# A change to a kernel

A Trainium2 kernel in raw Bass. Each change is traced through the code before it is run; then its result is given, and at the end why.

## The inputs

The reference program's inputs, by name, type and shape:

~~~text
L0_attn_hidden_states: float32 [4, 512, 256]
L0_attn_Wq: float32 [256, 256]
L0_attn_bq: float32 [256]
L0_attn_Wk: float32 [256, 64]
L0_attn_bk: float32 [64]
L0_attn_Wv: float32 [256, 64]
L0_attn_bv: float32 [64]
L0_attn_Wo: float32 [256, 256]
L0_attn_bo: float32 [256]
L0_ffn_ln_w: float32 [256]
L0_ffn_ff_ln_w: float32 [256]
L0_ffn_wq: float32 [256, 2048]
L0_ffn_wk: float32 [256, 512]
L0_ffn_wv: float32 [256, 512]
L0_ffn_wo: float32 [2048, 256]
L0_ffn_wg: float32 [256, 16]
L0_ffn_w1: float32 [16, 256, 256]
L0_ffn_w3: float32 [16, 256, 256]
L0_ffn_w2: float32 [16, 256, 256]
L1_attn_q_kernel: float32 [256, 2048]
L1_attn_k_kernel: float32 [256, 512]
L1_attn_v_kernel: float32 [256, 512]
L1_attn_out_kernel: float32 [2048, 256]
L1_ffn_in_gamma: float32 [256]
L1_ffn_in_beta: float32 [256]
L1_ffn_agg_w: float32 [256, 256]
L1_ffn_agg_b: float32 [256]
L1_ffn_pn_gamma: float32 [256]
L1_ffn_pn_beta: float32 [256]
L1_ffn_d1_w: float32 [256, 1024]
L1_ffn_d1_b: float32 [1024]
L1_ffn_d2_w: float32 [1024, 256]
L1_ffn_d2_b: float32 [256]
L1_ffn_bc_w: float32 [256, 256]
L1_ffn_bc_b: float32 [256]
L1_ffn_gate_w: float32 [256, 256]
L1_ffn_gate_b: float32 [256]
L1_ffn_out_gamma: float32 [256]
L1_ffn_out_beta: float32 [256]
~~~

## The kernel

This version passes the check below. Parts that the changes do not touch are left out, as marked.

~~~python
import itertools
import numpy as np
import concourse.bass as bass
from concourse import mybir
from contextlib import ExitStack
P = 128
B, S, D = 4, 512, 256
T = S // P
NT = B * T
KC = D // P
E, TOPK, H = 16, 4, 256
HC = H // P
KV = 4
# ... lines 14 to 18 left out
QW = 512
KW = 128
# ... lines 21 to 43 left out
        self.sem, self.n = sem, 0
    def up(self, by=1):
        self.n += by
        return (self, self.n)
# ... lines 48 to 52 left out
    def wait_ge(self, *values):
        flat, most = list(values), {}
        while flat:
            v = flat.pop()
            if isinstance(v, list):
                flat.extend(v)
            elif v is not None and v[1] > max(self.met.get(v[0], 0), most.get(v[0], 0)):
                most[v[0]] = v[1]
        for count, value in most.items():
            self.eng.wait_ge(count.sem, value)
            self.met[count] = value
class Own:
    def __init__(self, made):
        self.made, self.n = made, 0
    def turn(self):
        self.n += 1
        return (self.made, self.n - 1)
# ... lines 70 to 73 left out
        self.before, self.full, self.free = (bank.empty, bank.uses - 1), (bank.filled, bank.uses), (bank.empty, bank.uses)
# ... lines 75 to 80 left out
    def take(self):
        self.n += 1
        return Use(self.banks[(self.n - 1) % len(self.banks)])
class Slot:
    def __init__(self, ap, after):
        self.ap, self.after, self.users = ap, after, []
class Ring:
    def __init__(self, aps):
        self.slots, self.n = [Slot(a, []) for a in aps], 0
    def take(self):
        i = self.n % len(self.slots)
        self.slots[i] = Slot(self.slots[i].ap, self.slots[i].users)
        self.n += 1
        return self.slots[i]
class Step:
    def __init__(self, kind, of=None):
        self.kind, self.of = kind, of
# ... lines 98 to 103 left out
def cols(c0, n):
    return slice(c0, c0 + n)
class Plan:
    def __init__(self, nc, io, out, ctx):
        self.nc, self.io, self.out, self.ctx = nc, io, out, ctx
        self.order = []
        self.scalar_made, self.vector_made, self.pool_made = (self.count(n) for n in ("scalar_made", "vector_made", "pool_made"))
        banks = [ctx.enter_context(nc.psum_tensor(f"bank{i}", [P, BANK], F32)) for i in range(8)]
# ... lines 112 to 114 left out
        self.ident = top("ident", [P, P])
# ... lines 116 to 123 left out
        self.earlier, self.every = top("earlier", [P, P], BF16), top("every", [P, P], BF16)
# ... lines 125 to 136 left out
        def sb(name, shape, dt=F32):
            return stack.enter_context(self.nc.sbuf_tensor(f"{prefix}_{name}", shape, dt, side=side))
        return sb
    def step(self, kind, of=None):
        s = Step(kind, of)
        self.order.append(s)
        return s
# ... lines 144 to 146 left out
        s.made = [self.pool_made.up() for _ in range(2)]
# ... lines 148 to 160 left out
        s.after = [(b.empty, b.uses) for b in self.banks]
# ... lines 162 to 169 left out
        s.count, s.after = self.stage_loaded[i], slot.after
        slot.loaded = s.count.up(16 * len(pieces))
        return slot
    def split(self, slot, width, hi, lo, after=None, view=lambda a: a):
        s = self.step("split")
        s.raw, s.hi, s.lo, s.loaded, s.after = view(slot.ap[:, 0:width]), hi, lo, slot.loaded, after
        s.hi_made, s.lo_made = self.scalar_made.up(), self.pool_made.up()
        slot.users.append(s.lo_made)
        return s.lo_made
    def norm_buffers(self, sb, name, parts=P, tiles=T):
# ... lines 180 to 187 left out
        s.norm, s.tiles, s.eps, s.ready, s.after = norm, tiles, eps, ready, norm.read
# ... lines 189 to 193 left out
    def feature_major(self, srcs, ready, ring, hi, lo, scale=None, scale_ready=None, after=None):
        made, turned = [], []
# ... lines 196 to 206 left out
    def attention(self, ph, wide, roomy, ahead):
        nc, io = self.nc, self.io
        stack = ExitStack()
        sb = self.allocator(stack, f"p{ph}", ("left", "right")[ph % 2])
        A = Phase()
        A.wide = wide
        A.hd = hd = 128 if wide else 64
        A.nk = nk = KW // hd
# ... lines 215 to 217 left out
        A.scale = 1.0 / float(np.sqrt(hd))
# ... lines 219 to 232 left out
        A.n_all = sb("n_tiles", [P, 4 * D])
# ... lines 234 to 236 left out
        A.w_hi, A.w_lo = (sb(f"w_{s}", [P, 2, KC * WQKV], F32R) for s in ("hi", "lo"))
        A.o_hi, A.o_lo = (sb(f"o_{s}", [P, 2, KV * D], F32R) for s in ("hi", "lo"))
        A.cs, A.sn = sb("cos", [P, T, hd]), sb("sin", [P, T, hd])
        A.lnw = sb("lnw", [P, KC])
        A.mask = sb("mask", [P, 2 * P if wide else S], BF16)
# ... lines 242 to 244 left out
        s.after, s.count = fence, self.count(f"p{ph}_const")
        s.cos, s.sin = (io["rope1_cos"], io["rope1_sin"]) if wide else (io["rope0_cos"], io["rope0_sin"])
        s.norm_w = None if wide else io["L0_ffn_ln_w"]
        A.const = s.count.up(32 if wide else 48)
        s.zeroed, A.masked = self.pool_made.up(), self.pool_made.up()
        if wide:
            A.masked = self.pool_made.up()
        w_ready, o_ready, w_used, o_used = {}, {}, {}, {}
# ... lines 253 to 260 left out
            self.fence()
        A.aT_hi, A.aT_lo = (sb(f"aT_{s}", [P, B, KC, S], F32R) for s in ("hi", "lo"))
        rope_a = Ring([sb(f"rope_a{i}", [P, QW + KW])[:, :] for i in range(2)])
        rope_b = Ring([sb(f"rope_b{i}", [P, QW + KW])[:, :] for i in range(1)])
        tm = Ring([sb(f"tm{i}", [P, QW + nk * P])[:, :] for i in range(2)])
        v_sb = Ring([sb(f"v{i}", [P, T, KW])[:, :, :] for i in range(3)])
        q_st = Ring([sb(f"q{i}", [P, 8, P], F32R)[:, :, :] for i in range(5)])
# ... lines 268 to 274 stand in the diff
        n_tile = Ring([A.n_all[:, i * D:(i + 1) * D] for i in range(4)])
        if wide:
            sring, tring, wring = (Banks(self.banks[i:j]) for i, j in ((0, 2), (2, 4), (4, 8)))
        else:
            sring, tring = Banks(self.banks[0:4]), Banks(self.banks[4:8])
            wring = tring
        aT_ready, r2_read = {}, [None]
# ... lines 282 to 309 left out
        def prepare(c, b, unit):
# ... lines 311 to 315 left out
            rotated = {}
# ... lines 317 to 321 left out
        def products_of(c, b, unit, t, rotated):
            s = self.step("q_product", A)
            s.c, s.b, s.t, s.use, s.ready = c, b, t, wring.take(), [aT_ready[b], w_ready[c]]
            qb = s.use
            yield
            s = self.step("q_rotate", A)
            s.c, s.b, s.t, s.qb, s.kb, s.ready = c, b, t, qb, wring.take(), [aT_ready[b], w_ready[c]]
# ... lines 329 to 350 stand in the diff
            s.use, s.q = wring.take(), q_st.take()
            s.hi_made = self.scalar_made.up()
            yield
            k = self.step("k_turn", A)
            k.t, k.tm, k.q, k.q_use, k.q_hi = t, s.tm, s.q, s.use, s.hi_made
            k.use, k.k, k.hi_made = wring.take(), unit.k, self.scalar_made.up()
            s.tm.users.append(k.use.full)
            yield
            lo = self.step("k_low", A)
# ... lines 360 to 385 left out
        def exponentials():
            for sc in waiting:
                s = self.step("exp", A)
                s.o, s.j, s.use, s.prob, s.max_made = sc.o, sc.j, sc.use, sc.prob, sc.max_made
                sc.o.exps.append(sc.use.free)
            waiting.clear()
        def normalise(o):
            s = self.step("normalise", A)
            s.o, s.exps = o, o.exps
            s.inverted = self.vector_made.up()
# ... lines 396 to 401 stand in the diff
            if kt == o.nkt - 1:
                for pr in o.probs:
                    pr.users.append(s.use.full)
            o.prT.append(s.prT)
# ... lines 406 to 428 stand in the diff
            s.i = o.b * T + o.t
            s.res_ready = self.res_ready[s.i]
            self.res_ready[s.i] = s.use.free
            if not wide and o.c == NU - 1:
                done.append(s.i)
                if o.t % 2 or o.b == B - 1 and o.t == 2:
                    routing.append(self.route(self.routed, list(done), wring, 0 if (o.b, o.t) == (B - 1, T - 1) else 3))
                    done.clear()
# ... lines 437 to 445 left out
        made = Phase()
# ... lines 447 to 449 left out
        prev = settled = full = None
        pend = []
        for n_u, (c, b) in enumerate(units):
            unit = made
# ... lines 454 to 473 left out
            if not wide and (c, b) == (NU - 1, 0):
                self.routed = self.router(ph, A.rows, A.n_all, [x.users for x in n_tile.slots] + [self.sorted_clear], self.sorted_clear)
            for t, g in steps:
                if (t, g) == steps[-1] and c == 0 and b + 2 < B:
                    next(normed[b + 2])
                cur = group(c, b, unit, t, g)
                nturn = prev.nkt if prev else 0
# ... lines 481 to 491 stand in the diff
                    project_out(settled)
                    settled = None
                beside()
                if not wide:
                    scores(cur, 2, 3)
                for kt in range(0, min(2, nturn)):
                    turn(prev, kt)
# ... lines 499 to 504 stand in the diff
                    weighed = None
                for kt in range(2, nturn):
                    turn(prev, kt)
                exponentials()
                if wide:
                    scores(cur, 3)
                    exponentials()
                beside()
                settled = weighed
                pend = pend + [prev] if prev else []
                full = None
                if prev and prev.g == nk - 1:
                    full, pend = pend, []
                if g == nk - 1:
                    unit.q[t].users.append(cur.scored)
                prev = cur
            unit.k.users.append(cur.scored)
            for _ in back:
# ... lines 523 to 534 stand in the diff
        s = self.step("blank", A)
        s.zeroed, A.blanked = self.pool_made.up(), self.vector_made.up()
        s.after = self.tables_made
        A.blank_count = self.count(f"p{ph}_blanked")
    def clear(self, A, e):
        s = self.step("clear", A)
        s.e, s.after = e, self.sorted_read
# ... lines 542 to 561 left out
        s.count, s.after, s.tables = self.count(f"p{ph}_lnw"), w_free, self.tables_made
# ... lines 563 to 569 left out
        R.free = w_free
# ... lines 571 to 579 left out
        s.tiles, s.ready, s.after = tiles, [self.res_ready[i] for i in tiles], R.read.norm
# ... lines 581 to 593 left out
        s.n, s.padded, s.after = n, padded, R.read.norm
# ... lines 595 to 601 left out
        s.slots, s.ready, s.use = slots, made, ring.take()
        turn = s.use
        yield
        s = self.step("route_turned", R)
        s.n, s.use, s.hT = n, turn, R.hT.take()
# ... lines 607 to 609 left out
        s.n, s.hT, s.ready, s.use = n, hT, turn.free, ring.take()
# ... lines 611 to 614 left out
        s.n, s.use, s.after = n, logits, R.read.small
# ... lines 616 to 622 left out
        s.n, s.ready, s.use = n, picked, ring.take()
# ... lines 624 to 626 left out
        s.n, s.use, s.counted, s.slots, s.exped, s.place = n, ranks, R.counted, slots, exped, R.place.take()
# ... lines 628 to 630 left out
        s.inverted, s.placed = self.vector_made.up(), self.vector_made.up()
        s.gated = [self.vector_made.up() for _ in tiles]
        R.counted, R.read.small = s.use.free, [s.placed, s.use.free]
        ready = [s.placed, s.gated]
        yield
        s = self.step("route_send", R)
        s.slots, s.place, s.ready, s.clear = slots, place, ready, R.clear
# ... lines 638 to 649 left out
        sb = self.allocator(stack, f"p{ph}", ("left", "right")[ph % 2])
        yield
        A = Phase()
        R = self.routed
        fence = self.fence()
        A.w = sb("w", [P, E, EW])
        A.jump = sb("jump", [P, TOPK * TOPK - 1])
        A.upto = sb("upto", [P, E, E])
        A.day = sb("day", [P, 2])
        A.start = sb("start", [P, 2, E])
        A.iota = sb("iota", [P, 2 + 2 * E + TOPK * TOPK - 1], I32)
# ... lines 661 to 666 left out
        A.gate = sb("gate", [P, LATER])
        A.pick = sb("pick", [P, E])
        A.over = sb("over", [P, E, TOPK * TOPK - 1])
        A.cnt, A.ov, A.end, A.beg, A.lo, A.inn, A.w1 = (sb(n, [P, E]) for n in ("cnt", "ov", "end", "beg", "lo", "inn", "w1"))
        A.cum = sb("cum", [P, E, E])
        A.three, A.sums, A.list = sb("three", [P, 3, E]), sb("sums", [P, 3]), sb("list", [P, 2])
        A.li = sb("li", [1, 2 * P], I32)
        A.which = sb("which", [P, LATER + 1, E], BF16)
        A.one = sb("one", [P, LATER + 1, E])
        A.xin = sb("xin", [P, NT, D])
        upring, turnring, yring = Banks(self.banks[0:2]), Banks(self.banks[2:6]), Banks(self.banks[6:8])
        A.w_count = [self.count(f"p{ph}_w{e}") for e in range(E)]
# ... lines 679 to 681 left out
        s.after = fence
        s.upto = [self.pool_made.up() for _ in range(2)]
        s.iotas = [self.pool_made.up() for _ in range(5)]
        A.tables = [self.vector_made.up() for _ in range(3)]
# ... lines 686 to 737 left out
        A.add_count, A.added = [self.count(f"p{ph}_add{i}") for i in range(2)], [list(R.all_saved), list(self.saved)]
# ... lines 739 to 781 left out
    def small_attention(self, ph, ahead):
        io = self.io
        stack = ExitStack()
        sb = self.allocator(stack, f"p{ph}", ("left", "right")[ph % 2])
        A = Phase()
# ... lines 787 to 789 left out
        A.w_hi, A.w_lo = (sb(f"w_{s}", [P, KC, WW], F32R) for s in ("hi", "lo"))
        A.b_raw, A.sign, A.fill = sb("b_raw", [2, QK]), sb("sign", [2, 1]), sb("fill", [2, S])
        A.b_hi, A.b_st, A.ones = sb("b_hi", [2, QK], F32R), sb("b_st", [2, QK], F32R), sb("ones", [2, S], F32R)
        A.bv, A.bo = sb("bv", [P, KD]), sb("bo", [P, D])
# ... lines 794 to 800 left out
        s.after, s.count = self.boundary, self.count(f"p{ph}_const")
# ... lines 802 to 812 left out
        s.parts = [(lambda a, f=to: f(a[:, :]), lambda a, f=x: f(a[:, :])) for to, x in (by_group(0, D), by_group(D, KD))]
# ... lines 814 to 819 left out
        A.q_st = [sb(f"q_st{i}", [P, SKV, S], F32R) for i in range(2)]
        A.k_st = [sb(f"k_st{i}", [P, SKV, S], F32R) for i in range(2)]
        v_aug = Ring([sb(f"v_aug{i}", [P, T, SKV, VR])[:, :, :, :] for i in range(2)])
        s = self.step("small_ones", A)
        s.after, s.ones, s.count = fence, ones, self.count(f"p{ph}_ones")
# ... lines 825 to 833 left out
        prT = Ring([sb(f"prT{i}", [P, S])[:, :] for i in range(12)])
# ... lines 835 to 837 left out
        oT_hi, oT_lo = (Ring([sb(f"oT_{s}{i}", [P, KC, S], F32R)[:, :, :] for i in range(1)]) for s in ("hi", "lo"))
        norms = [self.norm_buffers(sb, f"ln{b}") for b in range(B)]
        n_tile = Ring([sb(f"n_tile{i}", [P, D])[:, :] for i in range(4)])
        sring, tring = Banks(self.banks[0:3]), Banks(self.banks[3:6])
        oring, wring, first_ring = Banks(self.banks[6:7]), Banks(self.banks[7:8]), Banks(self.banks[3:6] + self.banks[7:8])
# ... lines 843 to 954 left out
        def attend(b, qt):
# ... lines 956 to 958 left out
            def value(kv, kt, exps, ob, half):
# ... lines 960 to 966 left out
                weighed = s.use.full if kt == T - 1 else self.values_weighed.up()
# ... lines 968 to 982 left out
            for g in range(2):
                kv = qt * 2 + g
                ob = []
                for kt in range(T):
                    exps = []
# ... lines 988 to 999 left out
        def tail(b):
            oh, ol = oT_hi.take(), oT_lo.take()
            otm = o_tm_of[b]
            o_ready, turned = [], None
# ... lines 1004 to 1052 left out
    def thought(self, ph, final, roomy, ahead):
# ... lines 1054 to 1090 left out
        wring, cring = Banks(self.banks[0:6]), Banks(self.banks[6:8])
# ... lines 1092 to 1106 left out
        def gates(b):
            layer_norm(norm, [b * T + t for t in range(T - 1)])
            yield
            hi, lo = uT_hi.take(), uT_lo.take()
# ... lines 1111 to 1246 left out
def tensor_program(pe, plan):
    w = Gate(pe)
    ident = plan.ident
    experts_at = {e: e * EW for e in range(E)}
    w.wait_ge(plan.constants_made)
    for s in plan.order:
# ... lines 1253 to 1255 left out
        elif s.kind == "feature":
            w.wait_ge(s.use.before)
# ... lines 1258 to 1261 left out
        elif s.kind in ("q_product", "q_rotate"):
# ... lines 1263 to 1266 left out
            w.wait_ge(use.before, *s.ready)
            for k in range(KC):
                hi, lo = A.aT_hi[:, s.b, k, tok], A.aT_lo[:, s.b, k, tok]
# ... lines 1270 to 1273 left out
        elif s.kind == "q_turn":
            w.wait_ge(s.use.before, s.ready)
# ... lines 1276 to 1278 left out
        elif s.kind == "k_turn":
            w.wait_ge(s.use.before)
# ... lines 1281 to 1283 left out
        elif s.kind == "scores":
# ... lines 1285 to 1288 left out
            w.wait_ge(*(h.use.before for h in s.heads), *s.ready)
# ... lines 1290 to 1295 left out
                        ins.then_inc(h.use.full[0].sem)
        elif s.kind == "turn":
            o = s.o
            w.wait_ge(s.use.before)
            for j in range(KV):
                w.wait_ge(o.norms[j])
                ins = pe.transpose(s.use.ap[:, j * P:(j + 1) * P], o.probs[j].ap[:, s.kt * P:(s.kt + 1) * P], ident[:, :])
# ... lines 1303 to 1308 stand in the diff
                    w.wait_ge(o.prT_made[kt], o.u.v_made[o.t])
                    ins = pe.matmul(s.use.ap[cols(o.g * A.hd, A.hd), :], o.u.v.ap[:, o.k0 + kt, cols(o.g * A.hd, A.hd)],
                                    o.prT[kt].ap, start=kt == 0, stop=kt == first.nkt - 1)
            ins.then_inc(s.use.full[0].sem)
        elif s.kind == "project_out":
            c = s.o.c
            ohi = A.o_hi[:, c % 2, :].rearrange("p (j n) -> p j n", j=KV)
            olo = A.o_lo[:, c % 2, :].rearrange("p (j n) -> p j n", j=KV)
            out = s.use.ap[:, 0:D]
            w.wait_ge(s.use.before, *s.ready)
            for j in range(KV):
                hi, lo = s.hi.ap[:, cols(j * P, P)], s.lo.ap[:, cols(j * P, P)]
# ... lines 1321 to 1324 left out
        elif s.kind == "small_product":
            part, out = cols(s.c0, s.width), s.use.ap[0:s.width, :]
            w.wait_ge(s.use.before, *s.ready)
# ... lines 1328 to 1334 left out
        elif s.kind == "small_values":
            tok, part, out = cols(s.t * P, P), cols(D + KD, KD), s.use.ap[:, s.t * KD:(s.t + 1) * KD]
            w.wait_ge(s.use.before)
# ... lines 1338 to 1343 left out
        elif s.kind == "maximum":
            w.wait_ge(s.use.before, *s.ready)
# ... lines 1346 to 1348 left out
        elif s.kind == "store_maxima":
            w.wait_ge(s.use.before, s.lo, s.hi)
# ... lines 1351 to 1353 left out
        elif s.kind == "attend":
            rows = cols(s.r * RT, ROWS + 2)
            w.wait_ge(s.use.before, s.ready)
            pe.matmul(s.use.ap, A.k_st[s.b % 2][rows, s.kv, cols(s.kt * P, P)], A.q_st[s.b % 2][rows, s.kv, :],
                      start=True, stop=True).then_inc(s.use.full[0].sem)
        elif s.kind == "value":
            w.wait_ge(s.use.before, A.zeroed, *s.v_ready)
# ... lines 1361 to 1441 left out
        elif s.kind == "list_spread":
            w.wait_ge(s.turned.before, s.counted[-1])
# ... lines 1444 to 1446 left out
            for i, use in enumerate(s.uses):
                w.wait_ge(use.before, s.whiched)
# ... lines 1449 to 1451 left out
        elif s.kind == "block_turn":
            o = s.o
            w.wait_ge(o.turned.before, o.loaded)
# ... lines 1455 to 1457 left out
        elif s.kind == "block_up":
            o, k = s.o, s.half
            at = experts_at[o.i]
            w.wait_ge(o.up.before, o.turned.free, s.w_ready)
# ... lines 1462 to 1469 left out
        elif s.kind == "block_aturn":
            o = s.o
            w.wait_ge(o.at.before, o.up.free)
# ... lines 1473 to 1475 left out
        elif s.kind == "block_down":
            o = s.o
            at = experts_at[o.i]
            w.wait_ge(o.down.before, o.at.free)
# ... lines 1480 to 1483 left out
def scalar_program(act, plan):
    w = Gate(act)
    made = plan.scalar_made.sem
    for s in plan.order:
# ... lines 1488 to 1490 left out
        elif s.kind == "split":
            w.wait_ge(s.loaded, s.after)
            act.activation(s.hi, s.raw, ACT.Copy).then_inc(made)
        elif s.kind == "feature":
            w.wait_ge(s.use.full, *s.after)
            act.activation(s.hi, s.use.ap, ACT.Copy, scale=s.scale).then_inc(made)
        elif s.kind == "normed":
            for t, i in enumerate(s.tiles):
# ... lines 1499 to 1506 stand in the diff
        elif s.kind == "k_turn":
            w.wait_ge(s.use.full, s.k.after)
            act.activation(s.k.ap[:, 0, 0:A.nk, cols(s.t * P, P)], s.use.ap[:, 0:A.nk * P].rearrange("p (g n) -> p g n", g=A.nk),
                           ACT.Copy, scale=A.scale).then_inc(made)
        elif s.kind == "exp":
            sm, j = s.o.sm.ap, s.j
            w.wait_ge(s.max_made, s.prob.after, s.o.sm.after)
            act.activation(s.prob.ap[:, 0:s.o.w], s.use.ap[:, 0:s.o.w], ACT.Exp, bias=sm[:, 0, j:j + 1], scale=-1.0,
                           accum_out=sm[:, 1, j:j + 1]).then_inc(s.use.free[0].sem)
# ... lines 1516 to 1524 stand in the diff
            for out, x in s.parts:
                act.activation(out(A.b_hi), x(A.b_raw), ACT.Copy).then_inc(made)
        elif s.kind == "small_parts":
            r = slice(0, s.width)
            w.wait_ge(s.use.full, s.pp.after)
            act.activation(s.pp.ap[r, 0, :], s.use.ap[r, :], ACT.Copy, scale=s.sc).then_inc(made)
        elif s.kind == "store_maxima":
            w.wait_ge(s.use.full, s.after)
            act.activation(A.nm_p[s.qt % 2][:, :], s.use.ap[0:16, :], ACT.Copy).then_inc(s.use.free[0].sem)
# ... lines 1534 to 1536 left out
        elif s.kind == "value" and s.o:
            w.wait_ge(s.use.full, s.o.after)
            act.activation(s.o.ap, s.use.ap, ACT.Copy).then_inc(s.use.free[0].sem)
        elif s.kind == "thought_columns":
            w.wait_ge(s.use.full, s.after)
            act.activation(A.tT[:, :, :], s.use.ap[:, 0:KC * B].rearrange("p (k b) -> p k b", k=KC),
                           ACT.Copy).then_inc(s.use.free[0].sem)
# ... lines 1544 to 1550 left out
        elif s.kind == "broadcast":
            w.wait_ge(s.use.full)
            act.activation(A.bcast[:, s.b, :], s.use.ap[:, 0:D], ACT.Copy).then_inc(s.use.free[0].sem)
# ... lines 1554 to 1559 left out
        elif s.kind == "route_turned":
            n = s.n * D
            w.wait_ge(s.use.full, s.hT.after)
            act.activation(s.hT.ap[:, 0:n], s.use.ap[:, 0:n], ACT.Copy).then_inc(s.use.free[0].sem)
# ... lines 1564 to 1566 left out
        elif s.kind == "list_spread":
            for i, use in enumerate(s.uses):
                n = (LATER + 1) // 2
                w.wait_ge(use.full)
                act.activation(A.one[:, i * n:(i + 1) * n, :].rearrange("p d e -> p (d e)"), use.ap,
                               ACT.Copy).then_inc(use.free[0].sem)
        elif s.kind == "block_turn":
            o = s.o
            w.wait_ge(o.turned.full, o.hT.after)
            act.activation(o.hT.ap, o.turned.ap[:, 0:D], ACT.Copy).then_inc(o.turned.free[0].sem)
# ... lines 1577 to 1580 left out
def vector_program(dve, plan):
# ... lines 1582 to 1584 left out
    for s in plan.order:
# ... lines 1586 to 1599 left out
        elif s.kind == "feature":
            w.wait_ge(s.hi_made, *s.after)
            dve.scalar_tensor_tensor(s.lo, s.use.ap, s.scale, s.hi.bitcast(F32), ALU.mult, ALU.subtract).then_inc(s.use.free[0].sem)
        elif s.kind == "normed":
            n = s.norm
            w.wait_ge(s.rooted, s.r2_read)
            dve.tensor_tensor(A.r2[:, :], n.mv[:, :, 1], n.rs[:, :], ALU.mult).then_inc(made)
            w.wait_ge(s.squared[0])
            dve.tensor_tensor(n.ve[:, :], A.r2[:, :], n.rs[:, :], ALU.mult).then_inc(made)
            w.wait_ge(s.squared[1])
            dve.tensor_scalar(n.ve[:, :], n.ve[:, :], RMS_EPS, None, ALU.add).then_inc(made)
            for t, i in enumerate(s.tiles):
                w.wait_ge(s.saved, s.ready[t])
                dve.tensor_scalar(res[:, i, :], res[:, i, :], n.mv[:, t, 0:1], n.rs[:, t:t + 1],
                                  ALU.subtract, ALU.mult).then_inc(made)
        elif s.kind == "normed_wide":
            n = s.norm
            for t, i in enumerate(s.tiles):
                w.wait_ge(s.rooted, s.ready[t], s.slots[t].after)
                dve.tensor_scalar(s.slots[t].ap, res[:, i, :], n.mv[:, t, 0:1], n.rs[:, t:t + 1],
                                  ALU.subtract, ALU.mult).then_inc(made)
        elif s.kind in ("q_rotate", "k_rotate"):
            hd, hf = A.hd, A.hd // 2
            use, width, at = (s.qb, QW, 0) if s.kind == "q_rotate" else (s.kb, KW, QW)
            heads = width // hd
            x = use.ap[:, 0:width].rearrange("p (h d) -> p h d", d=hd)
            a = s.ra.ap[:, at:at + width].rearrange("p (h d) -> p h d", d=hd)
            b = s.rb.ap[:, at:at + width].rearrange("p (h d) -> p h d", d=hd)
            c_all = A.cs[:, s.t, 0:hd].unsqueeze(1).to_broadcast([P, heads, hd])
# ... lines 1629 to 1639 stand in the diff
            dve.tensor_tensor(s.q.ap[:, 4:8, :], x, s.q.ap[:, 0:4, :].bitcast(F32), ALU.subtract).then_inc(s.q_use.free[0].sem)
        elif s.kind == "k_low":
            tok = cols(s.t * P, P)
            w.wait_ge(s.hi_made, s.k.after)
            dve.scalar_tensor_tensor(s.k.ap[:, 1, 0:A.nk, tok], s.use.ap[:, 0:A.nk * P].rearrange("p (g n) -> p g n", g=A.nk),
                                     A.scale, s.k.ap[:, 0, 0:A.nk, tok].bitcast(F32),
                                     ALU.mult, ALU.subtract).then_inc(s.use.free[0].sem)
        elif s.kind == "scores":
            o = s.o
            w.wait_ge(A.masked)
            for h in s.heads:
                x = h.use.ap[:, 0:o.w]
                w.wait_ge(h.use.full, o.sm.after)
                dve.tensor_tensor_reduce(x, x, A.mask[:, A.mask.shape[1] - o.w:], -1.0, FAR, ALU.add, ALU.min,
                                         o.sm.ap[:, 0, h.j:h.j + 1]).then_inc(made)
        elif s.kind == "normalise":
            o = s.o
            w.wait_ge(*s.exps)
            dve.reciprocal(o.sm.ap[:, 2, :], o.sm.ap[:, 1, :]).then_inc(made)
            w.wait_ge(s.inverted)
# ... lines 1660 to 1665 stand in the diff
        elif s.kind == "project_out":
            w.wait_ge(s.use.full, s.res_ready)
            dve.tensor_tensor(res[:, s.i, :], s.use.ap[:, 0:D], res[:, s.i, :], ALU.add).then_inc(s.use.free[0].sem)
        elif s.kind == "small_normed":
            n, t = s.norm, s.t
            w.wait_ge(s.rooted, s.ready, s.slot.after)
            dve.tensor_scalar(s.slot.ap, res[:, s.i, :], n.mv[:, t, 0:1], n.rs[:, t:t + 1],
                              ALU.subtract, ALU.mult).then_inc(made)
        elif s.kind == "small_bias":
            for made_hi, (out, x) in zip(s.rounded, s.parts):
                w.wait_ge(made_hi, s.signed, s.loaded)
                dve.scalar_tensor_tensor(out(A.b_st), out(A.b_hi).bitcast(F32), A.sign[:, 0:1], x(A.b_raw), ALU.mult, ALU.add).then_inc(made)
        elif s.kind == "small_parts":
            r = slice(0, s.width)
            w.wait_ge(s.hi_made)
            dve.scalar_tensor_tensor(s.pp.ap[r, 1, :], s.use.ap[r, :], s.sc, s.pp.ap[r, 0, :].bitcast(F32),
                                     ALU.mult, ALU.subtract).then_inc(s.use.free[0].sem)
# ... lines 1683 to 1692 left out
        elif s.kind == "store_maxima":
# ... lines 1694 to 1698 left out
            dve.tensor_tensor(two[:, :, :, 1, :], x, A.nm_hi[:, :, :, :].bitcast(F32), ALU.subtract).then_inc(made)
        elif s.kind == "finish":
# ... lines 1701 to 1703 left out
            dve.reciprocal(rr, view[:, :, :, SD]).then_inc(made)
            w.wait_ge(s.inverted)
            dve.tensor_tensor(dst, view[:, :, :, 0:SD], rr.unsqueeze(3).to_broadcast([P, T, KV, SD]), ALU.mult).then_inc(s.use.free[0].sem)
# ... lines 1707 to 1709 left out
        elif s.kind == "thought_normed":
            n = s.norm
            for t, i in enumerate(s.tiles):
                w.wait_ge(s.rooted, s.ready[t])
                dve.tensor_scalar(A.u[:, i, :], res[:, i, :], n.mv[:, t, 0:1], n.rs[:, t:t + 1],
                                  ALU.subtract, ALU.mult).then_inc(made)
# ... lines 1716 to 1718 left out
        elif s.kind == "thought_ln":
            n = s.norm
            w.wait_ge(s.loaded, s.aggregated)
            dve.scalar_tensor_tensor(s.dst, s.src, n.mv[:, 0, 0:1], s.gamma[:, :], ALU.subtract, ALU.mult).then_inc(made)
# ... lines 1723 to 1828 left out
            def step():
                t = next(done)
                return t
# ... lines 1832 to 1893 left out
def pool_program(pool, plan):
    w = Gate(pool)
    made = plan.pool_made.sem
    own = Own(plan.pool_made)
    for s in plan.order:
# ... lines 1899 to 1901 left out
        elif s.kind == "constants":
            w.wait_ge(own.turn())
            pool.memset(plan.ident[:, :], 0.0).then_inc(made)
            w.wait_ge(s.zeroed)
            w.wait_ge(own.turn())
            pool.affine_select(out=plan.ident[:, :], in_=plan.ident[:, :], compare_op=ALU.not_equal, fill=1.0, base=0,
                               pattern=[[-1, P]], channel_multiplier=1).then_inc(made)
            w.wait_ge(own.turn())
            pool.memset(plan.half[:, :], -0.5).then_inc(made)
            w.wait_ge(own.turn())
            pool.memset(plan.every[:, :], 1.0).then_inc(made)
            w.wait_ge(own.turn())
            pool.memset(plan.earlier[:, :], 1.0).then_inc(made)
            w.wait_ge(own.turn())
            pool.affine_select(out=plan.earlier[:, :], in_=plan.earlier[:, :], compare_op=ALU.is_gt, fill=0.0, base=0,
                               pattern=[[1, P]], channel_multiplier=-1).then_inc(made)
            w.wait_ge(own.turn())
            pool.iota(plan.row_ids[:, :], [[CAP, E]], 1, 0).then_inc(made)
            w.wait_ge(own.turn())
            pool.iota(plan.token[:, :], [[P, NT + 1]], 0, 1).then_inc(made)
        elif s.kind == "split":
            w.wait_ge(s.hi_made)
            w.wait_ge(own.turn())
            pool.tensor_tensor(s.lo, s.raw, s.hi.bitcast(F32), ALU.subtract).then_inc(made)
        elif s.kind == "statistics":
            n = s.norm
            w.wait_ge(s.padded)
            w.wait_ge(own.turn())
            pool.tensor_tensor(n.rs[:, :], n.ve[:, :], plan.half[0:n.p, 0:n.n], ALU.pow).then_inc(made)
        elif s.kind == "attention_constants":
            w.wait_ge(own.turn())
            pool.memset(A.mask[:, :], 0.0).then_inc(made)
            w.wait_ge(s.zeroed)
            w.wait_ge(own.turn())
# ... lines 1936 to 1938 left out
            if A.wide:
                w.wait_ge(own.turn())
                pool.affine_select(out=A.mask[:, :P], in_=A.mask[:, :P], compare_op=ALU.is_ge, fill=NEG, base=0,
                                   pattern=[[1, P]], channel_multiplier=-1).then_inc(made)
        elif s.kind == "normed":
            w.wait_ge(s.squared[2])
            w.wait_ge(own.turn())
            pool.tensor_tensor(A.r2[:, :], s.norm.ve[:, :], plan.half[:, 0:T], ALU.pow).then_inc(made)
        elif s.kind == "k_rotate":
            nk, hd = A.nk, A.hd
            w.wait_ge(s.qb.free, s.tm.after)
            w.wait_ge(own.turn())
            pool.tensor_tensor(s.tm.ap[:, 0:QW], s.ra.ap[:, 0:QW], s.rb.ap[:, 0:QW], ALU.add).then_inc(made)
# ... lines 1952 to 1960 stand in the diff
            w.wait_ge(own.turn())
            pool.memset(A.sign[:, :], -1.0).then_inc(made)
            w.wait_ge(own.turn())
            pool.memset(A.sign[0:1, :], 0.0).then_inc(made)
        elif s.kind == "small_fills":
            for i, v in enumerate(s.v_aug):
                w.wait_ge(own.turn())
                pool.memset(v, 0.0).then_inc(made)
                w.wait_ge(s.v_zeroed[i])
                w.wait_ge(own.turn())
                pool.memset(v[:, :, :, SD], 1.0).then_inc(made)
            w.wait_ge(own.turn())
# ... lines 1973 to 1979 left out
        elif s.kind == "small_out":
            w.wait_ge(s.use.free, s.const)
            w.wait_ge(own.turn())
            pool.tensor_tensor(plan.res[:, s.i, :], plan.res[:, s.i, :], A.bo[:, :], ALU.add).then_inc(made)
        elif s.kind == "thought_constants":
            w.wait_ge(own.turn())
            pool.memset(A.sel[:, :, :], 0.0).then_inc(made)
            w.wait_ge(s.zeroed)
            w.wait_ge(own.turn())
            pool.affine_select(out=A.sel[:, :, :], in_=A.sel[:, :, :], compare_op=ALU.not_equal, fill=1.0, base=0,
                               pattern=[[-1, B], [0, P]], channel_multiplier=1).then_inc(made)
        elif s.kind == "gate_bias":
            w.wait_ge(*s.ready)
            for i in s.tiles:
                w.wait_ge(own.turn())
                pool.tensor_tensor(plan.res[:, i, :], plan.res[:, i, :], A.ob[:, :], ALU.add).then_inc(made)
        elif s.kind == "weight":
            w.wait_ge(*s.ready)
            for i in range(s.b * T, (s.b + 1) * T):
                w.wait_ge(own.turn())
                pool.tensor_tensor(A.gt[:, i, :], A.gt[:, i, :], A.bcast[:, s.b, :], ALU.mult).then_inc(made)
        elif s.kind == "blank":
            w.wait_ge(own.turn())
# ... lines 2003 to 2005 left out
        elif s.kind == "route_root":
            n = s.n
            w.wait_ge(s.padded, s.after, own.turn())
# ... lines 2009 to 2194 left out
~~~

## The check

Each version is built for the chip and then run in the instruction-level simulator with its race detector on. The run must end, and the outputs must be finite and agree with the reference within bounds. A version can fail by a data race, a semaphore race, a deadlock, NaN or inf, wrong values, a read of memory that it has not written, or a refusal by the build. The simulator fills memory that was never written with NaN and refuses most reads of bytes that still belong to an earlier tile.

## Change 1, to the kernel above

~~~diff
--- before.py
+++ after.py
@@ -268,7 +268,10 @@
         k_st = Ring([sb(f"k{i}", [P, 2, 2, S], F32R)[:, :, :, :] for i in range(2)])
         prob = Ring([sb(f"prob{i}", [P, S])[:, :] for i in range(8)])
         prT = Ring([sb(f"prT{i}", [P, KV * P])[:, :] for i in range(8)])
-        oT_hi, oT_lo = (Ring([sb(f"oT_{s}{i}", [P, KV * P], F32R)[:, :] for i in range(2)]) for s in ("hi", "lo"))
+        oT_hi, oT_lo = (Ring([sb(f"oT_{s}{i}", [P, KV * P], F32R)[:, :] for i in range(2 if wide else 1)]) for s in ("hi", "lo"))
+        if not wide:
+            oT = Ring([sb("oT", [P, KV * P])[:, :]])
+            inverse = Ring([sb(f"inverse{i}", [P, nk, KV])[:, :, :] for i in range(3)])
         small = Ring([sb(f"small{i}", [P, 3, KV])[:, :, :] for i in range(3)])
         norm = self.norm_buffers(sb, "ln")
         A.r2 = sb("rms", [P, T])
@@ -329,22 +332,18 @@
             s.ra, s.rb, s.tm = rope_a.take(), rope_b.take(), tm.take()
             kb = s.kb
             w_used[c] = kb.full
+            v = self.step("v_copy", A)
+            v.t, v.kb, v.v, v.made = t, kb, unit.v, self.scalar_made.up()
+            unit.v_made.append(v.made)
             yield
             k = self.step("k_rotate", A)
-            k.t, k.kb, k.qb, k.ra, k.rb, k.tm = t, kb, qb, s.ra, s.rb, s.tm
-            k.rotated = self.vector_made.up()
+            k.t, k.kb, k.qb, k.ra, k.rb, k.tm, k.v_made = t, kb, qb, s.ra, s.rb, s.tm, v.made
             k.q_sum, k.k_sum = self.pool_made.up(), self.pool_made.up()
             s.ra.users.append(k.k_sum)
             s.rb.users.append(k.k_sum)
             rotated[t] = s.tm, k.k_sum
-            if wide:
-                yield
-            v = self.step("v_copy", A)
-            v.t, v.kb, v.v, v.rotated = t, kb, unit.v, k.rotated
-            unit.v_made.append(kb.free)
             yield
-            if not wide:
-                yield
+            yield
         def turned_of(unit, t, rotated):
             s = self.step("q_turn", A)
             s.tm, s.ready = rotated
@@ -396,6 +395,17 @@
             o.norms = [self.vector_made.up() for _ in range(KV)]
             o.sm.users.append(o.norms[-1])
             o.prT, o.prT_made = [], []
+        def invert(o):
+            s = self.step("invert", A)
+            if o.g == 0:
+                o.inverse = inverse.take()
+            else:
+                o.inverse = pend[-1].inverse
+            s.o, s.exps, s.inverse = o, o.exps, o.inverse
+            o.inverted = self.vector_made.up()
+            o.sm.users.append(o.inverted)
+            o.norms = o.exps
+            o.prT, o.prT_made = [], []
         def turn(o, kt):
             s = self.step("turn", A)
             s.o, s.kt, s.use, s.prT = o, kt, tring.take(), prT.take()
@@ -406,23 +416,41 @@
             o.prT_made.append(s.use.free)
         def weigh(os):
             s = self.step("weigh", A)
-            s.os, s.use, s.hi, s.lo = os, wring.take(), oT_hi.take(), oT_lo.take()
-            s.hi_made = self.scalar_made.up()
+            s.os, s.spread = os, None
+            if not wide:
+                s.spread, s.inverse, s.inverted = wring.take(), os[0].inverse, [o.inverted for o in os]
+                s.inverse.users.append(s.spread.full)
+            s.use = wring.take()
+            if wide:
+                s.hi, s.lo, s.hi_made = oT_hi.take(), oT_lo.take(), self.scalar_made.up()
             for o in os:
                 for x in o.prT:
                     x.users.append(s.use.full)
                 if o.g == nk - 1 and o.t == T - 1:
                     o.u.v.users.append(s.use.full)
             return s
+        def divide(wd):
+            s = self.step("divide", A)
+            s.use, s.spread = wd.use, wd.spread
+            s.x = wd.x = oT.take()
         def low_parts(wd):
-            s = self.step("low_parts", A)
-            s.use, s.hi, s.lo, s.hi_made = wd.use, wd.hi, wd.lo, wd.hi_made
+            if wide:
+                s = self.step("low_parts", A)
+                s.use, s.hi, s.lo, s.hi_made = wd.use, wd.hi, wd.lo, wd.hi_made
+                wd.made = wd.use.free
+            else:
+                s = self.step("parts", A)
+                s.x, s.divided = wd.x, wd.spread.free
+                s.hi, s.lo = wd.hi, wd.lo = oT_hi.take(), oT_lo.take()
+                s.hi_made, s.lo_made = self.scalar_made.up(), self.pool_made.up()
+                wd.x.users.append(s.lo_made)
+                wd.made = s.lo_made
             return wd
         def project_out(wd):
             o = wd.os[0]
             s = self.step("project_out", A)
             s.o, s.hi, s.lo, s.use = o, wd.hi, wd.lo, wring.take()
-            s.ready = [wd.use.free, o_ready[o.c]]
+            s.ready = [wd.made, o_ready[o.c]]
             wd.hi.users.append(s.use.full)
             wd.lo.users.append(s.use.full)
             o_used[o.c] = s.use.full
@@ -481,11 +509,11 @@
                 scores(cur, *((0,) if wide else (0, 1)))
                 weighed = weigh(full) if full else None
                 if prev:
-                    normalise(prev)
+                    (normalise if wide else invert)(prev)
                 beside()
                 exponentials()
                 if weighed:
-                    weighed = low_parts(weighed)
+                    (low_parts if wide else divide)(weighed)
                 if wide:
                     scores(cur, 1)
                 if settled:
@@ -499,6 +527,8 @@
                 exponentials()
                 if wide:
                     scores(cur, 2)
+                elif weighed:
+                    low_parts(weighed)
                 beside()
                 if wide and weighed:
                     project_out(weighed)
@@ -523,12 +553,14 @@
                 pass
         if settled:
             project_out(settled)
-        if full:
-            project_out(low_parts(weigh(full)))
-        normalise(prev)
+        (normalise if wide else invert)(prev)
         for kt in range(prev.nkt):
             turn(prev, kt)
-        project_out(low_parts(weigh(pend + [prev])))
+        for os in ([full] if full else []) + [pend + [prev]]:
+            weighed = weigh(os)
+            if not wide:
+                divide(weighed)
+            project_out(low_parts(weighed))
         self.routing = itertools.chain(*routing)
         stack.close()
     def blank_rows(self, A, ph):
@@ -1303,6 +1335,13 @@
             ins.then_inc(s.use.full[0].sem)
         elif s.kind == "weigh":
             first = s.os[0]
+            if s.spread:
+                w.wait_ge(s.spread.before, *s.inverted)
+                for j in range(KV):
+                    for g in range(A.nk):
+                        ins = pe.matmul(s.spread.ap[cols(g * A.hd, A.hd), j * P:(j + 1) * P],
+                                        s.inverse.ap[:, g, j:j + 1].to_broadcast([P, A.hd]), ident[:, :], start=True, stop=True)
+                ins.then_inc(s.spread.full[0].sem)
             w.wait_ge(s.use.before)
             for kt in range(first.nkt):
                 for o in s.os:
@@ -1499,8 +1538,8 @@
                 w.wait_ge(s.centred[t], s.rms, s.slots[t].after)
                 act.activation(s.slots[t].ap, plan.res[:, i, :], ACT.Copy, scale=A.r2[:, t:t + 1]).then_inc(made)
         elif s.kind == "v_copy":
-            w.wait_ge(s.rotated, s.v.after)
-            act.activation(s.v.ap[:, s.t, :], s.kb.ap[:, KW:2 * KW], ACT.Copy).then_inc(s.kb.free[0].sem)
+            w.wait_ge(s.kb.full, s.v.after)
+            act.activation(s.v.ap[:, s.t, :], s.kb.ap[:, KW:2 * KW], ACT.Copy).then_inc(made)
         elif s.kind == "q_turn":
             w.wait_ge(s.use.full, s.q.after)
             act.activation(s.q.ap[:, 0:4, :], s.use.ap.rearrange("p (j n) -> p j n", j=QW // P), ACT.Copy).then_inc(made)
@@ -1516,9 +1555,15 @@
         elif s.kind == "turn":
             w.wait_ge(s.use.full, s.prT.after)
             act.activation(s.prT.ap, s.use.ap, ACT.Copy).then_inc(s.use.free[0].sem)
-        elif s.kind == "weigh":
+        elif s.kind == "weigh" and A.wide:
             w.wait_ge(s.use.full, s.hi.after)
             act.activation(s.hi.ap, s.use.ap, ACT.Copy).then_inc(made)
+        elif s.kind == "divide":
+            w.wait_ge(s.use.full, s.x.after)
+            act.activation(s.x.ap, s.use.ap, ACT.Copy).then_inc(s.use.free[0].sem)
+        elif s.kind == "parts":
+            w.wait_ge(s.divided, s.hi.after)
+            act.activation(s.hi.ap, s.x.ap, ACT.Copy).then_inc(made)
         elif s.kind == "small_bias":
             w.wait_ge(s.loaded, s.filled)
             act.activation(A.ones[:, :], A.fill[:, :], ACT.Copy).then_inc(made)
@@ -1629,11 +1674,12 @@
             s_left = A.sn[:, s.t, 0:hf].unsqueeze(1).to_broadcast([P, heads, hf])
             s_right = A.sn[:, s.t, hf:hd].unsqueeze(1).to_broadcast([P, heads, hf])
             w.wait_ge(use.full, A.const, s.ra.after)
+            if s.kind == "k_rotate":
+                w.wait_ge(s.v_made)
             dve.tensor_tensor(a, x, c_all, ALU.mult)
             w.wait_ge(s.rb.after)
             dve.tensor_tensor(b[:, :, 0:hf], x[:, :, hf:hd], s_left, ALU.mult)
-            ins = dve.tensor_tensor(b[:, :, hf:hd], x[:, :, 0:hf], s_right, ALU.mult)
-            ins.then_inc(s.qb.free[0].sem if s.kind == "q_rotate" else made)
+            dve.tensor_tensor(b[:, :, hf:hd], x[:, :, 0:hf], s_right, ALU.mult).then_inc(use.free[0].sem)
         elif s.kind == "k_turn":
             x = s.q_use.ap.rearrange("p (j n) -> p j n", j=QW // P)
             w.wait_ge(s.q_hi, s.q.after)
@@ -1660,6 +1706,13 @@
             for j in range(KV):
                 dve.tensor_scalar(o.probs[j].ap[:, 0:o.w], o.probs[j].ap[:, 0:o.w], o.sm.ap[:, 2, j:j + 1], None,
                                   ALU.mult).then_inc(made)
+        elif s.kind == "invert":
+            o = s.o
+            w.wait_ge(*s.exps, s.inverse.after)
+            dve.reciprocal(s.inverse.ap[:, o.g, :], o.sm.ap[:, 1, :]).then_inc(made)
+        elif s.kind == "divide":
+            w.wait_ge(s.spread.full, s.use.free)
+            dve.tensor_tensor(s.x.ap, s.x.ap, s.spread.ap, ALU.mult).then_inc(s.spread.free[0].sem)
         elif s.kind == "low_parts":
             w.wait_ge(s.hi_made, s.lo.after)
             dve.tensor_tensor(s.lo.ap, s.use.ap, s.hi.ap.bitcast(F32), ALU.subtract).then_inc(s.use.free[0].sem)
@@ -1952,9 +2005,13 @@
             to = s.tm.ap[:, QW:QW + nk * P].rearrange("p (g r d) -> p g r d", g=nk, r=nk)
             a, b = (x.ap[:, QW:QW + KW].rearrange("p (g d) -> p g d", g=nk).unsqueeze(2).to_broadcast([P, nk, nk, hd])
                     for x in (s.ra, s.rb))
-            w.wait_ge(s.rotated)
+            w.wait_ge(s.kb.free)
             w.wait_ge(own.turn())
             pool.tensor_tensor(to, a, b, ALU.add).then_inc(made)
+        elif s.kind == "parts":
+            w.wait_ge(s.hi_made, s.lo.after)
+            w.wait_ge(own.turn())
+            pool.tensor_tensor(s.lo.ap, s.x.ap, s.hi.ap.bitcast(F32), ALU.subtract).then_inc(made)
         elif s.kind == "small_bias":
             w.wait_ge(own.turn())
             pool.memset(A.fill[:, :], 1.0).then_inc(made)
~~~

### Trace

1. The hunks, in order.
- Rings: with `wide` false, `oT_hi`/`oT_lo` go from 2 slots to 1; `oT` (1 slot) and `inverse` (3 slots of [P, nk, KV]) are new.
- `products_of`: `v_copy` moves before `k_rotate` and takes a `scalar_made` number; `k.rotated` goes; yields are rearranged.
- `invert` stands in for `normalise` when narrow.
- `weigh`, `divide`, `low_parts`, `project_out`: one more `wring` bank (`spread`), and a new step `parts` with a `pool_made` number.
- Main loop and tail: new calls, and the tail weighs `full` later.
- PE: broadcast matmuls into `spread`. ACT: `v_copy`, `divide`, `parts`. DVE: `k_rotate` increments, `invert`, `divide`. Pool: `parts`, and the wait on `s.kb.free`.

2. Space. Narrow before: 2 x 2 x 2048 = 8192 bytes per partition. After: 2 x 2048 + 2048 + 3 x 32 = 6240. The use falls. Wide is unchanged. Names `oT` and `inverse0..2` do not meet `oT_hi0`.

3. Do the counts still match? `k_rotate` lost one `vector_made.up()`, and DVE now increments `use.free[0].sem` there instead of `made`. For `q_rotate`, `use` is `qb`, as before; for `k_rotate` it is `kb`. ACT no longer increments `kb.free`, so the bank gets exactly one empty per use. `v_copy` takes one `scalar_made.up()` and does one `.then_inc(made)`. Narrow `weigh` drops its ACT number and `parts` takes it. `parts` takes one Pool number and makes one increment behind one `own.turn()`. `invert` takes one vector number and makes one increment. Each number is taken as its step is appended, so the values follow queue order.

4. Yields in `products_of`. Wide before: one after `k_rotate`, one after `v_copy`. Narrow before: two after `v_copy`. After: one after `k_rotate`, and one more. The total is the same for both, so the pacing is kept.

5. Can ACT and DVE meet in bank `kb`? ACT waits `s.kb.full`, reads columns 128 to 255 and increments `made`. DVE waits `use.full` and then `s.v_made` before its first read. The Trainium skill's PSUM page calls for ordering by bank, not by address, even for two reads; `w.wait_ge(s.v_made)` gives it. The next PE write waits for `kb.free`, incremented after the DVE reads, themselves after ACT's. `q_rotate` reads `qb`, another bank. Pool's sum of the K columns waits `s.kb.free`, which follows the writes of `ra` and `rb`. V readers wait `o.u.v_made[o.t]`, now the scalar number. All closed.

6. Which `inverse` slot does each group get? nk = 2. Group 0 (g=0) is inverted in iteration 1 and takes slot 0; then `pend=[group0]`. Iteration 2 inverts group 1 (g=1) with `pend[-1].inverse`, slot 0; afterwards `full=[0,1]` and `pend=[]`. Iteration 3 weighs the pair and inverts group 2 into slot 1. A middle pair n is inverted in 2n+1 and 2n+2 and weighed in 2n+3. At the end `prev` has g=1 and `pend` holds its g=0 partner. Slot reuse waits `s.inverse.after`, the spread three pairs back, issued in iteration 2n-3. Closed.

7. Softmax state. `o.norms = o.exps` is a live list with four entries at program time; `turn` waits entry j, incremented by the ACT instruction that wrote `prob` j. All four are appended in the group's own iteration, before its turns. `prob` is released by the last turn's `use.full`. `sm` row 1 is written by ACT, and DVE waits every exp before `reciprocal`; the slot is released by `o.inverted`. Row 0 was read by the same exps. Closed.

8. Does the spread hold the right numbers? lhsT is `inverse[:, g, j:j+1]` broadcast to [128, 64], rhs is the 128x128 identity. Output [m, n] = inverse[n, g, j]. It lands in partitions 64g to 64g+63, columns 128j to 128j+127: 512 fp32 in all, one bank. The weighed output has head dimension in the same partitions and (j, query) in columns, so the product divides the right element. Each matmul has `start=True, stop=True` on disjoint elements; the PSUM page says that start clears bits, not data, and nothing accumulates there. Both columns of `inverse` are written before `*s.inverted` passes. Both operands are printed as default dtype, and the stationary operand reads SBUF with a zero free step; its partition step is normal. The Trainium skill does not forbid a repeated column.

9. `divide`. ACT waits `use.full` and `x.after`, copies and frees `use`. DVE waits `spread.full` and `use.free`, multiplies `x` by one PSUM input, and increments `spread.free`. ACT `parts` waits that value and `hi.after`; Pool waits `hi_made` and `lo.after`, and reads only SBUF. The Pool reader of `x` is in `x.users`, and it waited for ACT's read too, so the next `divide` overwrites nothing live. PE waits `wd.made`, the Pool number, which follows `hi_made`.

10. Are one-slot `hi`/`lo` a cycle? Pair n is split in iteration 2n+3; `project_out` of pair n-1 was appended in 2n+2. Its `use.full` lies earlier in plan order. The last pair follows `project_out(settled)`. No forward wait.

11. Banks 4 to 7 serve turns, products, weigh and spread. Let spread take number c, use c+1. Spread is freed at `divide`, after one `beside()`. Would PE need take c+4 before that? It would take three takes inside one `beside()`. The visible segments of `products_of`, `turned_of` and route take one each, so product plus route gives c+2 and c+3. Then `project_out` or turns come after `divide`. A bank held from the `beside()` before sees two takes between, the same as the two turns between other `beside()` calls. The body of `beside` is left out, and so are the feature segments; this is the one place that cannot be fully closed.

12. Tail, wide. `full` is now weighed after the turns of `prev`. At most 2 + 2 `prT` slots are live out of 8, and slots older than those belong to groups already weighed. `oT_hi`/`oT_lo` keep two slots there, and `wd.made` is `use.free`. `weigh` on ACT is guarded by `A.wide`, so narrow `s.hi` is never read where it is unset. `pend` is a closure cell, current at each call.

13. Forecast. No certain fault was found. The riskiest new access is DVE's in-place multiply of `x` with the spread bank, closed by `w.wait_ge(s.spread.full, s.use.free)` and by `s.divided` for the reader. The residual risk is a slot cycle over the four shared banks in the omitted `beside`. A pass is expected.

Verdict before the run: it passes the check (chance of passing: 82 in 100).

### Result

The version passed the check. It also gave the right result on a Trainium2 chip.

## Why change 1 passed

A near version failed with a data race:

~~~text
PsumBankConflict: PSUM bank conflict (core 0): Activation READ(bank7) and the earlier DVE READ(bank7) both use PSUM bank 7, partitions 0-31, and nothing orders them: the earlier instruction is DVE instruction #25 and engine Activation is only synchronized with DVE instructions through #20.
Prior Instruction I-6403 : DVE TensorTensor out=[dt.float32@p0_rope_b0_set+512:[[640, 128], [64, 2], [1, 32]]] in=[dt.float32@bank7_set+32:[[512, 128], [64, 2], [1, 32]], dt.float32@p0_sin_set:[[256, 128], [0, 2], [1, 32]]] op=AluOpType.mult 
[cut]
~~~

From that version to this one:

~~~diff
--- before.py
+++ after.py
@@ -1675,9 +1675,9 @@
             s_right = A.sn[:, s.t, hf:hd].unsqueeze(1).to_broadcast([P, heads, hf])
             w.wait_ge(use.full, A.const, s.ra.after)
+            if s.kind == "k_rotate":
+                w.wait_ge(s.v_made)
             dve.tensor_tensor(a, x, c_all, ALU.mult)
             w.wait_ge(s.rb.after)
             dve.tensor_tensor(b[:, :, 0:hf], x[:, :, hf:hd], s_left, ALU.mult)
-            if s.kind == "k_rotate":
-                w.wait_ge(s.v_made)
             dve.tensor_tensor(b[:, :, hf:hd], x[:, :, 0:hf], s_right, ALU.mult).then_inc(use.free[0].sem)
         elif s.kind == "k_turn":
~~~

`v_copy` and `k_rotate` read the same bank, `kb`, from two engines. ACT takes columns `KW:2 * KW` after only `w.wait_ge(s.kb.full, s.v.after)`, and DVE takes the K columns. Disjoint columns do not help. The Trainium skill's PSUM page says that two engines on one bank and quadrant collide, reads against reads included, and the checker's message applies the same rule.

The line that keeps this right is `w.wait_ge(s.v_made)`, placed before `dve.tensor_tensor(a, x, c_all, ALU.mult)`. All three DVE reads of `kb` then follow ACT's copy. The last one increments `use.free`, so the next PE write follows both readers.

In the near version that wait stood just before the third multiply, leaving the first two unordered with ACT. The message names I-6403, a DVE multiply that reads `bank7_set+32` and writes `p0_rope_b0_set+512`. That is the second multiply: `x[:, :, hf:hd]` with hf = 32, into `b` at QW = 512. The opposing access is an Activation read of bank7, likely `v_copy`, since the message prints no instruction for it. Moving the wait up is the whole difference between the two versions.

The kernel before the change was kept safe by the opposite order: `v_copy` waited for `s.rotated`, DVE's last read.

The trace in hindsight. The forecast was right. Step 5 decided it: it applied the bank rule to two reads at disjoint columns and closed them with `w.wait_ge(s.v_made)` ahead of the first DVE read. Recounted: 6240 bytes after against 8192 before; pair n weighed in iteration 2n+3; slot reuse behind iteration 2n-3; c+4 is the take that returns to the bank of `spread`. Step 11 rested on the left-out body of `beside`; the pass settles its doubt about a bank cycle for this schedule. Step 8 closed the broadcast stationary operand on the absence of a rule; the simulator pass and the right result on the chip settle that as well. Step 13 named the `divide` multiply as riskiest, while the near failure lay at step 5's place.

To carry over. When a change reverses which of two engines reads a shared PSUM bank first, check that the new wait stands before the second engine's first access to that bank, not merely before its last, even when both only read and their columns are disjoint.
